# A change to a kernel

A Trainium2 kernel in raw Bass. Each change is traced through the code before it is run; then its result is given, and at the end why.

## The inputs

From the reference program:

~~~python
kernel_name = 'mk_cond_seq_d4_seqx_r4_3467d0'
~~~

The reference program's inputs, by name, type and shape:

~~~text
x: float32 [16, 256, 256]
cond_256: float32 [16, 64]
L0_cond_attn_gamma_w: float32 [256, 64]
L0_cond_attn_beta_w: float32 [256, 64]
L0_cond_W_q: float32 [256, 256]
L0_cond_W_k: float32 [256, 256]
L0_cond_W_v: float32 [256, 256]
L0_cond_W_o: float32 [256, 256]
L0_cond_attn_alpha_w: float32 [256, 64]
L0_cond_ffn_gamma_w: float32 [256, 64]
L0_cond_ffn_beta_w: float32 [256, 64]
L0_cond_gate_w: float32 [1024, 256]
L0_cond_hidden_w: float32 [1024, 256]
L0_cond_out_w: float32 [256, 1024]
L0_cond_out_b: float32 [256]
L0_cond_ffn_alpha_w: float32 [256, 64]
L1_cond_norm_w: float32 [256, 64]
L1_cond_up_w: float32 [2048, 256]
L1_cond_down_w: float32 [256, 1024]
L2_cond_Wd: float32 [128, 256]
L2_cond_bd: float32 [128]
L2_cond_Wu: float32 [256, 128]
L2_cond_bu: float32 [256]
L2_cond_Wdd: float32 [32768, 64]
L2_cond_bdd: float32 [32768]
L2_cond_Wdu: float32 [32768, 64]
L2_cond_bdu: float32 [32768]
L3_cond_weight: float32 [256]
L3_cond_bias: float32 [256]
L3_cond_lin_w: float32 [256, 64]
L3_cond_lin_b: float32 [256]
~~~

## The kernel

This version passes the check below. Parts that the changes do not touch are left out, as marked.

~~~python
from contextlib import ExitStack
import concourse.bass as bass
from concourse import mybir
F32 = mybir.dt.float32
F32R = mybir.dt.float32r
BF16 = mybir.dt.bfloat16
ALU = mybir.AluOpType
ACT = mybir.ActivationFunctionType
AX_X = mybir.AxisListType.X
P = 128
NB, T, D = 16, 256, 256
C = 64
DC = D // P
TT = T // P
H, DH = 16, 16
NPAIR = H // 2
F = 1024
# ... lines 18 to 29 left out
class Batch:
    def __init__(self, i, off=0):
        self.i, self.off = i, off
    def of(self, mul, add=0):
        return self.i * mul + (self.off * mul + add)
    def follows(self):
        return not isinstance(self.i, int) or self.i + self.off > 0
class Count:
    def __init__(self, sem, per=1):
        self.sem, self.per = sem, per
    def at(self, batch, k=None, back=0):
        return batch.of(self.per, (self.per if k is None else k) - back * self.per)
def known(eng, value):
    if not isinstance(value, int):
        eng.compute_val(value)
    return value
def build(nc, xT, condT, w_cond, w_qkvT, w_oT, w_ghT, w_outT, out_b, w_upT, w_downT,
          w_hyper, head_rows, adapt_w, adapt_b, bd, bu, ln_w, ln_b, lin_b, ident_in, out):
    with ExitStack() as ctx:
        def sb(name, shape, dt=F32, stack=ctx):
            return stack.enter_context(nc.sbuf_tensor(name, shape, dt))
        def sem(name, per=1):
            return Count(ctx.enter_context(nc.semaphore(name)), per)
        bank = [ctx.enter_context(nc.psum_tensor(f"bank{i}", [P, 512], F32)) for i in range(8)]
# ... lines 54 to 56 left out
        k_dram = nc.dram_tensor("k_dram", [H * DH, 2, T], F32, kind="Internal").ap()
# ... lines 58 to 67 left out
        cond_w = w_early[0:C, 0, :]
        w_down = w_early[:, 1, :]
# ... lines 70 to 73 left out
        up_lo = sb("up_lo", [P, DC, 2 * F], F32R)
        down = sb("down", [P, FC, D], BF16)
# ... lines 76 to 78 left out
        mean_w = sb("mean_w", [P, P])
        down_scale = sb("down_scale", [P, 1])
# ... lines 81 to 86 left out
        x_in = sb("x_in", [P, DC, T])
        x_res = sb("x_res", [P, DC, T])
        x1 = sb("x1", [P, DC, T])
        par_a1 = sb("par_a1", [P, 2, DC])
        par_a2 = sb("par_a2", [P, 3, DC])
        h1 = sb("h1", [P, DC, T])
        y1 = sb("y1", [P, T])
        k_stack = sb("k_stack", [P, H, T], F32R)
# ... lines 95 to 99 left out
        v_aug = sb("v_aug", [P, TT, H, 2 * DH])
# ... lines 101 to 115 left out
        with ExitStack() as st:
# ... lines 117 to 123 left out
            w_abs, w_mean, w_rec = (w_stats[:, i:i + 1] for i in range(3))
            ones = sb("ones", [P, P], stack=st)
# ... lines 126 to 139 left out
        raw = [(w_ghT[0:P, :], gh_hi[:, 0, :], gh_lo[:, 0, :]),
               (w_ghT[P:D, :], gh_hi[:, 1, :], gh_lo[:, 1, :]),
# ... lines 142 to 144 left out
               (w_upT[P:D, :], up_hi[:, 1, :], up_lo[:, 1, :])]
# ... lines 146 to 158 left out
        act_u = sb("act_u", [P, TT, F])
# ... lines 160 to 163 left out
        q_int = sb("q_int", [P, F], BF16)
        q_T = sb("q_T", [P, TT, FC, P], BF16)
        mlp_y = sb("mlp_y", [P, TT, D])
        x3 = sb("x3", [P, DC, T])
        adapt = sb("adapt", [P, 512])
        adapt_h = sb("adapt_h", [P, T])
        xc = sb("xc", [P, DC, T])
        sq4 = adapt[:].rearrange("p (c t) -> p c t", c=DC)
# ... lines 172 to 177 stand in the diff
        n2_act, n2_pe, n2_dve, n2_hi = sem("n2_act", DC + 2), sem("n2_pe"), sem("n2_dve", 7), sem("n2_hi")
        n3_act, n3_pe, n3_dve, n3_hi, n3_lo = sem("n3_act", 3), sem("n3_pe"), sem("n3_dve", 4), sem("n3_hi", DC), sem("n3_lo", DC)
        n4_act, n4_pe, n4_dve = sem("n4_act", 2), sem("n4_pe", 2), sem("n4_dve", 5)
        q_mm, k_mm, v_mm = sem("q_mm"), sem("k_mm"), sem("v_mm", TT)
# ... lines 182 to 194 left out
                                                     sem("x4_dve", 2))
        y4_ln, x5_pool = sem("y4_ln"), sem("x5_pool", 4)
        t_qT, t_down, t_y, t_yT, t_x3, t_ad, t_adh, t_au, t_mean, t_xc, t_sq, t_var, t_ln, t_guess, t_mul = (
            sem(n) for n in ("t_qT", "t_down", "t_y", "t_yT", "t_x3", "t_ad", "t_adh", "t_au", "t_mean", "t_xc", "t_sq", "t_var",
# ... lines 199 to 205 stand in the diff
        par_ready = sem("par_ready")
        tanh_act, table, ternary, abs_mm = sem("tanh_act"), sem("table"), sem("ternary"), sem("abs_mm")
        w_hi, w_lo = sem("w_hi"), sem("w_lo")
# ... lines 209 to 211 left out
        TABLE = 9 + 3 * DC
# ... lines 213 to 215 left out
        def rows(t):
            return t.rearrange("(c p) t -> p c t", p=P)
        def bat(b):
            return b.of(1)
        def batch_of(tensor, b):
            return tensor[bass.ds(bat(b), 1)].rearrange("o a b -> (o a) b")
        def cond_of(b, first, last):
            return cond_dram[:, bass.ds(bat(b), 1), first * DC:(last + 1) * DC].rearrange("p o k -> p (o k)")
# ... lines 224 to 229 stand in the diff
            run(Batch(2), Batch(1), Batch(0), Batch(3))
            with eng.Fori(3, NB - 1) as i:
                run(Batch(i), Batch(i, -1), Batch(i, -2), Batch(i, 1))
            run(Batch(NB - 1), Batch(NB - 2), Batch(NB - 3), None)
            drain(Batch(NB - 1), Batch(NB - 2))
        def maxima(c):
            return range(0, 3) if c == 0 else range(2 * c + 1, 2 * c + 3)
        def half(t):
            return slice(t * P, (t + 1) * P)
        def starts(b):
            return b is not None and not b.follows()
        with nc.Block() as block:
            @block.sync
            def _(sp):
                def load_x(b):
                    if b.follows():
                        sp.wait_ge(n1_dve.sem, n1_dve.at(b, back=1))
                    sp.dma_start(x_in[:], rows(batch_of(xT, b))).then_inc(x_in_dma.sem, 16)
                    sp.dma_start(par_a1[:].rearrange("p k c -> p (k c)"),
                                 cond_of(b, A_GAMMA, A_BETA)).then_inc(x_in_dma.sem, 16)
                def write_qk(b):
                    for x, dram in enumerate((q_dram, k_dram)):
# ... lines 252 to 258 stand in the diff
                        sp.dma_start(dram.rearrange("(t p) l n -> p t (l n)", p=P),
                                     qk_split[:, x].rearrange("p t l n -> p t (l n)").bitcast(F32)).then_inc(qk_dram_w.sem, 16)
                def stack_qk(b):
                    if b.follows():
                        sp.wait_ge(s_mm.sem, s_mm.at(b, back=1))
                    for a in range(2):
                        sp.dma_start(q_stack[64 * a + 63:64 * a + 64, :, :].bitcast(F32), zero_row).then_inc(stack_dma.sem, 16)
                    sp.wait_ge(qk_dram_w.sem, qk_dram_w.at(b))
                    for a in range(2):
                        even = slice(64 * a, 64 * a + 32, 2)
                        odd = slice(64 * a + 1, 64 * a + 32, 2)
                        third = slice(64 * a + 32, 64 * a + 64, 2)
# ... lines 271 to 284 stand in the diff
                        par_value = known(sp, n2_dve.at(b, back=1))
                        sp.wait_ge(x1_dve.sem, res_value)
                        sp.wait_ge(n2_dve.sem, par_value)
                    sp.dma_start(x_res[:], rows(batch_of(xT, b))).then_inc(x_res_dma.sem, 16)
                    sp.dma_start(par_a2[:].rearrange("p k c -> p (k c)"),
                                 cond_of(b, NEG_ALPHA, F_BETA)).then_inc(x_res_dma.sem, 16)
                def run(a, f, g, nxt):
# ... lines 292 to 300 left out
                    if g:
# ... lines 302 to 305 left out
                        else:
                            adapt_value = known(sp, au_mm.at(g, back=1))
                            par_value = known(sp, x5_pool.at(g, back=1))
# ... lines 309 to 314 left out
                        sp.dma_start(adapt[:, 256:512],
                                     delta_dram[:, bass.ds(g.of(1, NB), 1), :][0:P // 2]
                                     .rearrange("m o (q n) -> m (o q) n", n=D)).then_inc(adapt_dma.sem, 16)
                        sp.dma_start(par_g[:], cond_of(g, OFFSET, OFFSET))\
                            .then_inc(adapt_dma.sem, 16)
                    if a:
                        row_value = known(sp, max_row.at(a))
                        mm_value = known(sp, max_mm.at(a))
# ... lines 323 to 335 left out
                    if g:
                        sp.wait_ge(x5_pool.sem, x5_pool.at(g))
                        sp.dma_start(rows(batch_of(out, g)), xc[:]).then_inc(out_dma.sem, 16)
                def load_adapter(b):
# ... lines 340 to 345 left out
                    sp.dma_start(adapt[:, 256:512],
                                 delta_dram[:, bass.ds(b.of(1, NB), 1), :][0:P // 2]
                                 .rearrange("m o (q n) -> m (o q) n", n=D)).then_inc(adapt_dma.sem, 16)
                    sp.dma_start(par_g[:], cond_of(b, OFFSET, OFFSET))\
                        .then_inc(adapt_dma.sem, 16)
                def drain(f, g):
# ... lines 352 to 356 left out
                    sp.dma_start(rows(batch_of(out, g)), xc[:]).then_inc(out_dma.sem, 16)
                    load_adapter(f)
                    for t in range(TT):
                        sp.wait_ge(t_out.sem, DC * (t + 1))
                        sp.dma_start(rows(batch_of(out, f))[:, :, half(t)], xc[:, :, half(t)]).then_inc(out_dma.sem, 16)
                for c in range(DC):
                    sp.dma_start(x_in[:, c, :], rows(batch_of(xT, Batch(0)))[:, c, :]).then_inc(x_in_dma.sem, 16)
# ... lines 364 to 371 stand in the diff
                sp.wait_ge(init_dve.sem, 4)
                for a in range(2):
                    sp.dma_start(k_stack[64 * a + 63:64 * a + 64].rearrange("r (m a) n -> r a m n", a=2)[:, a].bitcast(F32),
                                 one_row).then_inc(init_dma.sem, 16)
                sp.dma_start(w_down.rearrange("p (c n) -> p c n", n=D), w_downT.rearrange("(c p) n -> p c n", p=P))\
                    .then_inc(down_in.sem, 16)
# ... lines 378 to 386 stand in the diff
                sp.wait_ge(table.sem, TABLE - 1)
# ... lines 388 to 393 stand in the diff
            @block.gpsimd
            def _(pool):
                def layer_out(b):
# ... lines 397 to 402 left out
                    for c in range(DC):
                        pool.tensor_scalar(xc[:, c, :], xc[:, c, :], neg_w2[:, c:c + 1], par_g[:, c:c + 1], ALU.mult, ALU.add)\
                            .then_inc(x5_pool.sem, 1)
                def sum_a(b):
                    pool.wait_ge(n1_act.sem, n1_act.at(b, 1))
                    pool.tensor_tensor(h1[:, 0, :], h1[:, 0, :], h1[:, 1, :], ALU.add).then_inc(n1_sum.sem, 1)
                def sum_g(b):
                    pool.wait_ge(n3_act.sem, n3_act.at(b, 1))
                    pool.tensor_tensor(sq3[:, 0, :], sq3[:, 0, :], sq3[:, 1, :], ALU.add).then_inc(n3_sum.sem, 1)
                def sum_x(b):
                    pool.wait_ge(x4_dve.sem, x4_dve.at(b))
                    pool.tensor_tensor(adapt_h[:], x3[:, 0, :], x3[:, 1, :], ALU.add).then_inc(n4_sum.sem, 1)
                def sum_square_x(b):
                    pool.wait_ge(n4_act.sem, n4_act.at(b, 1))
                    pool.tensor_tensor(sq4[:, 0, :], sq4[:, 0, :], sq4[:, 1, :], ALU.add).then_inc(n4_sum.sem, 1)
                def low_part(n, quarters=range(4)):
                    _, hi, lo = raw[n]
                    pool.wait_ge(w_hi.sem, n + 1)
                    for q in quarters:
                        part = slice(512 * q, 512 * (q + 1))
                        pool.tensor_tensor(lo[:, part], w_raw[:, n, part], hi[:, part].bitcast(F32), ALU.subtract)\
                            .then_inc(w_lo.sem, 1)
                def run(a, f, g, nxt):
# ... lines 426 to 444 left out
                    if g:
                        if starts(g):
                            pool.wait_ge(table.sem, TABLE)
# ... lines 448 to 450 left out
                        pool.tensor_tensor(adapt[:], adapt[:], adapt_base[:], ALU.add).then_inc(adapt_w_ready.sem, 1)
# ... lines 452 to 457 left out
                def adapter_weights(b):
                    pool.wait_ge(adapt_dma.sem, adapt_dma.at(b))
                    pool.tensor_tensor(adapt[:], adapt[:], adapt_base[:], ALU.add).then_inc(adapt_w_ready.sem, 1)
# ... lines 461 to 470 left out
                def hyper_load(n):
                    if n >= 4:
                        pool.wait_ge(hyper_mm.sem, n - 3 if n < EARLY else n - 1)
# ... lines 474 to 480 stand in the diff
                low_part(1)
                pool.wait_ge(max_dma.sem, max_dma.at(Batch(0)))
# ... lines 483 to 489 stand in the diff
            @block.tensor
            def _(pe):
                def mean(at, src):
                    for c in range(DC):
                        mm = pe.matmul(at, mean_w[:], src[:, c, :], start=(c == 0), stop=(c == DC - 1))
                    return mm
                def mean_of_sum(at, total):
                    return pe.matmul(at, mean_w[:], total, start=True, stop=True)
                def norm_a(b, summed=False):
                    pe.wait_ge(n1_act.sem, n1_act.at(b, 1))
                    if summed:
                        pe.wait_ge(n1_sum.sem, n1_sum.at(b, back=2))
                        mean_of_sum(bank[4][:, 0:T], h1[:, 0, :]).then_inc(n1_pe.sem, 1)
                    else:
                        mean(bank[4][:, 0:T], h1).then_inc(n1_pe.sem, 1)
                def project_qk(b, only=(0, 1), second=False):
                    pe.wait_ge(n1_dve.sem, n1_dve.at(b))
# ... lines 507 to 510 left out
                    for x, done in ((0, q_mm), (1, k_mm)):
                        if x not in only:
                            continue
                        for t in range(2):
                            for c in range(DC):
                                mm = pe.matmul(halves(x)[:, t, :], w_qkv[:, c, x * D + t * P:x * D + (t + 1) * P], h1[:, c, :],
                                               start=(c == 0), stop=(c == DC - 1))
                        mm.then_inc(done.sem, 1)
                def project_v(b, t):
                    pe.wait_ge(n1_dve.sem, n1_dve.at(b))
                    if t == 0 and b.follows():
                        pe.wait_ge(o_dve.sem, o_dve.at(b, 5, back=1))
                    for c in range(DC):
                        mm = pe.matmul(halves(2)[:, t, :], h1[:, c, t * P:(t + 1) * P], w_qkv[:, c, 2 * D:3 * D],
                                       start=(c == 0), stop=(c == DC - 1))
                    mm.then_inc(v_mm.sem, 1)
# ... lines 527 to 533 stand in the diff
                    if n == 1:
                        pe.wait_ge(qk_lo.sem, qk_lo.at(split, 2))
                    if n == 2:
                        pe.wait_ge(v_ready.sem, v_ready.at(b))
                    if n >= 3:
                        pe.wait_ge(max_red.sem, max_red.at(b, n - 2))
                    pe.matmul(bank[n % 3][:], q_stack[:, pair, qt * P:(qt + 1) * P],
                              k_stack[:, 2 * pair:2 * pair + 2, :], start=True, stop=True).then_inc(max_mm.sem, 1)
# ... lines 542 to 546 left out
                def scores(b, h, nxt=None):
# ... lines 548 to 552 left out
                    if h == 6 and nxt:
                        pe.wait_ge(n1_dve.sem, n1_dve.at(nxt, 4))
                    for k in range(TT):
                        mm = pe.matmul(halves(SCORE_BANKS[h])[:, k, :], k_stack[:, h, k * P:(k + 1) * P], q_stack[:, h // 2, :],
# ... lines 557 to 574 left out
                def norm_f(b):
                    if b.follows():
                        pe.wait_ge(g_dve.sem, g_dve.at(b, back=1))
                    for c in range(DC):
                        pe.wait_ge(n2_act.sem, n2_act.at(b, c + 1))
                        mm = pe.matmul(bank[4][:, 0:T], mean_w[:], h2[:, c, :], start=(c == 0), stop=(c == DC - 1))
                    mm.then_inc(n2_pe.sem, 1)
                def gate(b, c):
# ... lines 583 to 588 left out
                    for x in range(2):
                        n = 0
                        for w, h in ((gh_hi, h2_hi), (gh_lo, h2_hi), (gh_hi, h2_lo)):
                            for d in range(DC):
                                mm = pe.matmul(at[:, x, :], w[:, d, x * F + c * P:x * F + (c + 1) * P], h[:, d, :],
# ... lines 594 to 608 left out
                def drain_norm_g(b):
                    pe.wait_ge(n3_act.sem, n3_act.at(b, 1))
                    for t in range(TT):
                        for c in range(DC):
                            mm = pe.matmul(bank[3][:, t:t + 1], sq3[:, c, t * P:(t + 1) * P], mean_w[:, 0:1],
# ... lines 614 to 621 left out
                def norm_g(b, g=None):
# ... lines 623 to 627 left out
                    for t in range(TT):
                        mm = pe.matmul(bank[7][:, t:t + 1], sq3[:, 0, t * P:(t + 1) * P], mean_w[:, 0:1], start=True, stop=True)
# ... lines 630 to 702 left out
                def run(a, f, g, nxt):
                    if starts(f):
                        pe.wait_ge(abs_mm.sem, 1)
                        pe.wait_ge(ternary.sem, TERNARY)
# ... lines 707 to 709 left out
                        pe.wait_ge(small_in.sem, 16 * 6)
                    for c in range(FC + 2):
# ... lines 712 to 720 left out
                        if a and c == FC - 1:
                            if starts(a):
                                pe.wait_ge(small_in.sem, 16 * 6)
                            max_turn(a)
                        if nxt and f and c == FC:
                            pe.wait_ge(g_dve.sem, g_dve.at(f, 7))
                            norm_a(nxt, summed=True)
# ... lines 728 to 731 left out
                        if a and c == FC - 2:
                            max_scores(a, 15)
                        if starts(a) and c in (6, 8, 9):
# ... lines 735 to 742 stand in the diff
                    if a:
                        for h in range(3, 5):
                            scores(a, h)
# ... lines 746 to 771 left out
                    if a:
                        if starts(a):
                            pe.wait_ge(wo_in.sem, 16)
# ... lines 775 to 795 left out
                def tail_down(t):
                    pe.wait_ge(t_qT.sem, t + 1)
                    for c in range(FC):
                        mm = pe.matmul(bank[DOWN[t]][:, 0:D], q_T[:, t, c, :], down[:, c, :], start=(c == 0), stop=(c == FC - 1))
# ... lines 800 to 824 left out
                def drain(f, g):
# ... lines 826 to 856 left out
                    tail_adapter_down(f, 1)
                    tail_mean(0)
                    tail_adapter_up(1)
# ... lines 860 to 866 stand in the diff
                        for c in range(DC):
                            mm = pe.matmul(to[:, (m * DC + c) * NB:(m * DC + c + 1) * NB],
                                           cond_w[:, m * D + c * P:m * D + (c + 1) * P], cond_t[0:C, 0:NB],
                                           start=True, stop=True)
# ... lines 871 to 886 stand in the diff
                def square(dst, src, count):
                    act.activation(dst, src, ACT.Square).then_inc(count.sem, 1)
                def guess(y, bank_n, eps, count, b, k):
# ... lines 890 to 900 stand in the diff
                        act.wait_ge(n1_dve.sem, n1_dve.at(b, back=1))
                    guess(y1, 4, eps_rms, n1_act, b, 2)
                def split_qk(b, second=False):
                    if second:
                        act.wait_ge(qk_dram_w.sem, qk_dram_w.at(b, back=1))
# ... lines 906 to 910 left out
                def copy_v(b):
                    act.wait_ge(v_mm.sem, v_mm.at(b))
                    to = v_aug[:].rearrange("p k h w -> p (k h) w").rearrange("p (c a j) w -> p c a j w", a=2, j=4)
                    at = bank[2][:].rearrange("p (c a j r) -> p c a j r", a=2, j=4, r=DH)
                    for a in range(2):
                        act.activation(to[:, :, a, :, DH * a:DH * (a + 1)], at[:, :, a], ACT.Copy).then_inc(v_ready.sem, 1)
# ... lines 917 to 921 left out
                def exps(b, h):
                    act.wait_ge(s_mm.sem, s_mm.at(b, h + 1))
                    if h == 0:
                        act.wait_ge(qk_dram_w.sem, qk_dram_w.at(b if b.follows() else Batch(1)))
                    if h >= SLOTS:
                        act.wait_ge(pv_mm.sem, pv_mm.at(b, (h - SLOTS) // 4 + 1))
                    act.activation(probs[:, h % SLOTS], halves(SCORE_BANKS[h]), ACT.Exp, scale=float(H / D) ** 0.5).then_inc(s_exp.sem, 1)
# ... lines 929 to 933 left out
                def square_f(b):
# ... lines 935 to 937 left out
                    for c in range(DC):
                        act.wait_ge(x1_dve.sem, x1_dve.at(b, c + 1))
                        square(h2[:, c, :], x1[:, c, :], n2_act)
# ... lines 941 to 948 left out
                def bias_x1(b):
                    act.wait_ge(n2_dve.sem, n2_dve.at(b, 4))
                    act.wait_ge(par_f_dma.sem, par_f_dma.at(b))
                    for c in range(DC):
                        act.activation(x1[:, c, :], x1[:, c, :], ACT.Identity, bias=par_f[:, 1, c:c + 1]).then_inc(x1_bias.sem, 1)
# ... lines 954 to 963 left out
                def square_g(b):
# ... lines 965 to 967 left out
                    square(sq3[:], x2_new[:], n3_act)
# ... lines 969 to 995 left out
                def square_x(b):
                    act.wait_ge(n4_dve.sem, n4_dve.at(b, 2))
                    square(sq4, xc[:], n4_act)
# ... lines 999 to 1012 left out
                def raw_load(n):
                    src, dst = raw[n][0], w_raw[:, n, :]
                    if len(src.shape) == 3:
                        dst = dst.rearrange("p (c n) -> p c n", n=D)
                    act.dma_start(dst, src).then_inc(raw_in[n].sem, 16)
                def high_part(n):
                    act.wait_ge(raw_in[n].sem, 16)
                    if n >= 3:
                        act.wait_ge(cond_mm.sem, 2)
                        act.wait_ge(ternary.sem, TERNARY)
                    act.activation(raw[n][1], w_raw[:, n, :], ACT.Copy).then_inc(w_hi.sem, 1)
                def run(a, f, g, nxt):
# ... lines 1025 to 1028 left out
                    for c in range(FC + 1):
# ... lines 1030 to 1035 left out
                        if nxt and f and c == 1:
                            square_a(nxt)
# ... lines 1038 to 1044 left out
                    if nxt and f:
                        guess_a(nxt)
# ... lines 1047 to 1076 left out
                    if f:
                        guess_g(f)
                    if g:
                        guess_x(g)
# ... lines 1081 to 1087 stand in the diff
                        for s in range(4):
                            act.wait_ge(hyper_out[s].sem, 16 * NHY // 4)
                    if f:
                        act.preload_act_table_set("gelu_and_others")
# ... lines 1092 to 1145 left out
                act.wait_ge(x_in_dma.sem, 32)
                square(h1[:], x_in[:], n1_act)
                act.wait_ge(consts.sem, 4)
                guess_a(Batch(0))
                act.wait_ge(qkv_in.sem, 16)
                raw_load(0)
                raw_load(1)
# ... lines 1153 to 1166 stand in the diff
                whole(act, run, drain)
            @block.vector
            def _(dve):
                def newton(b, y, n, eps, count, k, to=None):
                    v = bank[n][:, 0:T]
                    dve.scalar_tensor_tensor(v, v, eps, y[:], ALU.add, ALU.mult).then_inc(count.sem, 1)
                    dve.wait_ge(count.sem, count.at(b, k + 1))
                    dve.tensor_tensor(v, v, y[:], ALU.mult).then_inc(count.sem, 1)
                    dve.wait_ge(count.sem, count.at(b, k + 2))
                    to = y[:] if to is None else to
                    dve.scalar_tensor_tensor(to, v, 3.0, y[:], ALU.subtract, ALU.mult).then_inc(count.sem, 1)
# ... lines 1178 to 1187 stand in the diff
                        dve.tensor_scalar(h1[:, c, :], h1[:, c, :], par_a1[:, 0, c:c + 1], par_a1[:, 1, c:c + 1],
                                          ALU.mult, ALU.add).then_inc(n1_dve.sem, 1)
                def low_qk(b, only=(0, 1)):
                    for x in only:
# ... lines 1192 to 1194 left out
                def row_max(b, n):
# ... lines 1196 to 1200 left out
                    dve.tensor_reduce(neg_max[:, qt, :, pair:pair + 1].rearrange("p a o -> p (a o)"), halves(n % 3), AX_X, ALU.max,
                                      negate=True).then_inc(max_red.sem, 1)
                def normalise(b, u, between=None):
                    k = 8 * u
                    even, odd = rows_of[:, 0:1], rows_of[:, 1:2]
# ... lines 1206 to 1212 left out
                    dve.tensor_scalar(den_raw[:], tile[:, 0, :], odd, None, ALU.mult).then_inc(o_dve.sem, 1)
                    dve.wait_ge(o_dve.sem, o_dve.at(b, k + 1))
                    dve.scalar_tensor_tensor(den_raw[:], tile[:, 1, :], even, den_raw[:], ALU.mult, ALU.add).then_inc(o_dve.sem, 1)
                    dve.wait_ge(o_dve.sem, o_dve.at(b, k + 2))
                    dve.tensor_copy(idle, eps_rms)
                    dve.stream_shuffle(den[:], den_raw[:], [(DH + i) % 32 for i in range(32)]).then_inc(o_dve.sem, 1)
                    dve.tensor_scalar(num, tile[:, 0, :], even, None, ALU.mult).then_inc(o_dve.sem, 1)
                    dve.wait_ge(o_dve.sem, o_dve.at(b, k + 4))
                    dve.scalar_tensor_tensor(num, tile[:, 1, :], odd, num, ALU.mult, ALU.add).then_inc(o_dve.sem, 1)
# ... lines 1222 to 1232 left out
                def residual_1(b, chunks=range(DC)):
# ... lines 1234 to 1236 left out
                    for c in chunks:
                        dve.wait_ge(wo_mm.sem, wo_mm.at(b, c + 1))
                        dve.scalar_tensor_tensor(x1[:, c, :], bank[WO_BANKS[c]][:, 0:T], par_a2[:, 0, c:c + 1], x_res[:, c, :],
                                                 ALU.mult, ALU.add).then_inc(x1_dve.sem, 1)
                def norm_f(b):
                    dve.wait_ge(n2_act.sem, n2_act.at(b))
                    newton(b, y2, 4, EPS_RMS, n2_dve, 0, to=bank[4][:, 0:T])
                def scaled_f(b):
                    dve.tensor_tensor(h2[:], x1[:], wide(bank[4][:, 0:T]), ALU.mult).then_inc(n2_dve.sem, 1)
                    dve.wait_ge(n2_dve.sem, n2_dve.at(b, 4))
                    for c in range(DC):
                        dve.tensor_scalar(h2[:, c, :], h2[:, c, :], par_a2[:, 1, c:c + 1], par_a2[:, 2, c:c + 1],
                                          ALU.mult, ALU.add).then_inc(n2_dve.sem, 1)
# ... lines 1250 to 1260 left out
                def residual_2(b):
# ... lines 1262 to 1267 left out
                    for c in range(DC):
                        dve.scalar_tensor_tensor(x2_new[:, c, :], halves(3)[:, c, :], par_f[:, 0, c:c + 1], x1[:, c, :],
                                                 ALU.mult, ALU.add).then_inc(x2_dve.sem, 1)
                def norm_g(b, at=7):
                    v = bank[at][:, 0:TT]
                    dve.wait_ge(n3_act.sem, n3_act.at(b))
                    dve.scalar_tensor_tensor(v, v, EPS_RMS, y3[:], ALU.add, ALU.mult).then_inc(n3_dve.sem, 1)
# ... lines 1275 to 1294 left out
                def quantise_max(b, t):
                    dve.wait_ge(u_dve.sem, u_dve.at(b, UC * t + UC))
                    m = slice(t, t + 1)
                    dve.tensor_reduce(q_max[:, m], act_u[:, t], AX_X, ALU.max, apply_absolute_value=True).then_inc(q_dve.sem, 1)
                def quantise_factors(b, t):
                    m, k = slice(t, t + 1), 7 * t
# ... lines 1301 to 1305 left out
                    dve.reciprocal(q_scale[:, m], q_clip[:, m]).then_inc(q_dve.sem, 1)
                    dve.tensor_scalar(q_back[:, m], q_clip[:, m], down_scale[:], 1.0 / 127.0, ALU.mult, ALU.mult)\
# ... lines 1308 to 1310 left out
                def quantise_round(b, t):
                    m, k = slice(t, t + 1), 7 * t
                    dve.wait_ge(q_dve.sem, q_dve.at(b, k + 5))
                    dve.tensor_scalar(act_u[:, t], act_u[:, t], q_scale[:, m], MAGIC, ALU.mult, ALU.add).then_inc(q_dve.sem, 1)
# ... lines 1315 to 1335 left out
                def residual_3(b):
# ... lines 1337 to 1340 left out
                    dve.tensor_tensor(x3[:], halves(6), x2[:], ALU.add).then_inc(x3_dve.sem, 1)
                def relu(b):
# ... lines 1343 to 1345 left out
                    dve.tensor_scalar(adapt_h[:], bank[7][:, 0:T], bd_c[:], 0.0, ALU.add, ALU.max).then_inc(ad_h.sem, 1)
                def residual_4(b):
                    dve.wait_ge(au_mm.sem, au_mm.at(b))
                    for c in range(DC):
                        dve.scalar_tensor_tensor(x3[:, c, :], halves(6)[:, c, :], bu_c[:, c:c + 1], x3[:, c, :], ALU.add, ALU.add)\
# ... lines 1351 to 1360 left out
                    newton(b, y4, 6, EPS_LN, n4_dve, 2)
                def hyper_evict(n):
                    dve.wait_ge(hyper_mm.sem, n + 1)
# ... lines 1364 to 1369 stand in the diff
                    for n in range(4):
                        part = slice(512 * n, 512 * (n + 1))
                        dve.wait_ge(ternary.sem, 4 + 3 * n)
                        dve.tensor_scalar(w_part[:], w_down[:, part], w_rec, MAGIC, ALU.mult, ALU.add).then_inc(ternary.sem, 1)
                        dve.wait_ge(ternary.sem, 5 + 3 * n)
                        dve.tensor_scalar(w_part[:], w_part[:], MAGIC, 1.0, ALU.subtract, ALU.min).then_inc(ternary.sem, 1)
                        dve.wait_ge(ternary.sem, 6 + 3 * n)
                        dve.tensor_scalar(down_all[:, part], w_part[:], -1.0, None, ALU.max).then_inc(ternary.sem, 1)
                def run(a, f, g, nxt):
                    if starts(f):
                        dve.wait_ge(consts.sem, 6)
                        dve.wait_ge(ternary.sem, TERNARY)
# ... lines 1382 to 1397 left out
                    if nxt and f:
                        norm_a(nxt)
                    if g:
                        scaled_y(g)
                    if nxt and f:
                        scaled_a(nxt)
# ... lines 1404 to 1442 left out
                def tail_qT(t):
                    dve.wait_ge(qT_mm.sem, qT_mm.at(Batch(NB - 1), t + 1))
                    dve.tensor_scalar(q_T[:, t].rearrange("p c n -> p (c n)"), bank[TURN[t]][:].bitcast(BF16), -128.0, None, ALU.max)\
                        .then_inc(t_qT.sem, 1)
                def tail_y(t):
                    dve.wait_ge(t_down.sem, t + 1)
                    dve.tensor_scalar(mlp_y[:, t, :], bank[DOWN[t]][:, 0:D], q_back[:, t:t + 1], None, ALU.mult).then_inc(t_y.sem, 1)
                def tail_x3(t):
                    dve.wait_ge(t_yT.sem, t + 1)
                    dve.tensor_tensor(x3[:, :, half(t)], bank[TURN[t]][:, 0:D].rearrange("p (c n) -> p c n", n=P),
                                      x2_new[:, :, half(t)], ALU.add).then_inc(t_x3.sem, 1)
                def tail_relu(t):
                    dve.wait_ge(t_ad.sem, t + 1)
                    dve.tensor_scalar(adapt_h[:, half(t)], bank[DOWN[t]][:, 0:P], bd_c[:], 0.0, ALU.add, ALU.max)\
                        .then_inc(t_adh.sem, 1)
                def tail_x4(t):
                    dve.wait_ge(t_au.sem, t + 1)
                    for c in range(DC):
                        dve.scalar_tensor_tensor(x3[:, c, half(t)], bank[TURN[t]][:, c * P:(c + 1) * P], bu_c[:, c:c + 1],
                                                 x3[:, c, half(t)], ALU.add, ALU.add).then_inc(t_x4.sem, 1)
# ... lines 1463 to 1469 left out
                def tail_norm(t):
                    v, y = bank[TURN[t]][:, 0:P], y4[:, half(t)]
                    dve.wait_ge(t_guess.sem, t + 1)
                    dve.scalar_tensor_tensor(v, v, EPS_LN, y, ALU.add, ALU.mult).then_inc(t_newton.sem, 1)
# ... lines 1474 to 1528 left out
                dve.memset(mean_w[:], 1.0 / D).then_inc(consts.sem, 1)
                dve.memset(ones[:], 1.0).then_inc(consts.sem, 1)
                dve.memset(eps_rms, EPS_RMS).then_inc(consts.sem, 1)
                dve.memset(eps_ln, EPS_LN).then_inc(consts.sem, 1)
                dve.memset(q_stack[:].bitcast(F32), 0.0).then_inc(init_dve.sem, 1)
                dve.memset(zero_row, 0.0).then_inc(init_dve.sem, 1)
                dve.memset(one_row, 1.0).then_inc(init_dve.sem, 1)
                dve.memset(v_aug[:], 1.0).then_inc(init_dve.sem, 1)
# ... lines 1537 to 1553 stand in the diff
                dve.tensor_scalar(par[:, NEG_ALPHA], src[:, 2], -1.0, None, ALU.mult).then_inc(table.sem, 1)
                dve.tensor_scalar(par[:, F_GAMMA], src[:, 3], -0.5, None, ALU.mult).then_inc(table.sem, 1)
                dve.tensor_copy(par[:, F_BETA], src[:, 4]).then_inc(table.sem, 1)
                dve.tensor_scalar(par[:, L1_SCALE], src[:, 6], 1.0, None, ALU.add).then_inc(table.sem, 1)
                dve.tensor_copy(par[:, F_ALPHA], src[:, 5]).then_inc(table.sem, 1)
                for c in range(DC):
                    dve.tensor_scalar(tanh_t[:, c, :], tanh_t[:, c, :], ln_b_c[:, c:c + 1], ln_w_c[:, c:c + 1],
                                      ALU.add, ALU.mult).then_inc(table.sem, 1)
                dve.wait_ge(table.sem, 7 + DC)
                for c in range(DC):
                    dve.tensor_scalar(par[:, ALPHA_B, c, :], par[:, F_ALPHA, c, :], out_b_c[:, c:c + 1], None,
                                      ALU.mult).then_inc(table.sem, 1)
                    dve.tensor_scalar(par[:, OFFSET, c, :], tanh_t[:, c, :], ln_b_c[:, c:c + 1], None, ALU.add)\
                        .then_inc(table.sem, 1)
                dve.wait_ge(table.sem, 7 + 3 * DC)
                dve.tensor_copy(par_t[:].rearrange("p b k c -> p k c b"), par[:]).then_inc(table.sem, 1)
                dve.wait_ge(small_in.sem, 16 * 6)
                dve.wait_ge(table.sem, TABLE - 1)
                dve.scalar_tensor_tensor(adapt_base[:], adapt_bias[:], 0.1, adapt_base[:], ALU.mult, ALU.add)\
# ... lines 1573 to 1589 stand in the diff
def kernel(**inputs):
    import numpy as np
    import concourse.bacc as bacc
    from concourse.bass_utils import run_bass_kernel_spmd
    v = {k: np.asarray(a) for k, a in inputs.items()}
    t = lambda name: v[name].T
    wdd = v["L2_cond_Wdd"].reshape(BN, D, C).transpose(2, 1, 0).reshape(C, D * BN)
    wdu = v["L2_cond_Wdu"].reshape(D, BN, C).transpose(2, 1, 0).reshape(C, D * BN)
    def chunked(a):
        return a.reshape(DC, P, BN).transpose(1, 0, 2).reshape(P, DC * BN)
    arrays = {
        "xT": v["x"].transpose(0, 2, 1),
        "condT": t("cond_256"),
        "w_cond": np.concatenate([t(n) for n in (
# ... lines 1604 to 1606 left out
        "w_oT": t("L0_cond_W_o").reshape(DC, 2, 4, DH, D).transpose(0, 2, 1, 3, 4).reshape(D, D),
        "head_rows": np.stack([(np.arange(P) // DH + 1) % 2, np.arange(P) // DH % 2], axis=1).astype(np.float32),
# ... lines 1609 to 1615 left out
        "adapt_b": np.concatenate([chunked(v["L2_cond_bdd"].reshape(BN, D).T), v["L2_cond_bdu"].reshape(D, BN).T], axis=1),
# ... lines 1617 to 1630 left out
~~~

## The check

Each version is built for the chip and then run in the instruction-level simulator with its race detector on. The run must end, and the outputs must be finite and agree with the reference within bounds. A version can fail by a data race, a semaphore race, a deadlock, NaN or inf, wrong values, a read of memory that it has not written, or a refusal by the build. The simulator fills memory that was never written with NaN and refuses most reads of bytes that still belong to an earlier tile.

## Change 1, to the kernel above

~~~diff
--- before.py
+++ after.py
@@ -172,6 +172,7 @@
         y4 = sb("y4", [P, T])
         x_in_dma, x_res_dma = sem("x_in_dma", 32), sem("x_res_dma", 32)
         qk_dram_w, stack_dma = sem("qk_dram_w", 32), sem("stack_dma", 16 * 14)
+        first_k_dma, x_ahead = sem("first_k_dma"), sem("x_ahead")
         max_dma = sem("max_dma", 32)
         par_f_dma, adapt_dma, out_dma = sem("par_f_dma", 16), sem("adapt_dma", 64), sem("out_dma", 16)
         n1_act, n1_pe, n1_dve = sem("n1_act", 3), sem("n1_pe"), sem("n1_dve", 6)
@@ -199,7 +200,7 @@
                              "t_ln", "t_guess", "t_mul"))
         t_x4, t_newton, t_out = sem("t_x4", DC), sem("t_newton", 3), sem("t_out", DC)
         TURN, DOWN = (0, 2), (1, 4)
-        cond_in, vec_in, small_in, qkv_in, wo_in = sem("cond_in"), sem("vec_in"), sem("small_in"), sem("qkv_in"), sem("wo_in")
+        cond_in, cond_late, vec_in, small_in, qkv_in, wo_in = sem("cond_in"), sem("cond_late"), sem("vec_in"), sem("small_in"), sem("qkv_in"), sem("wo_in")
         raw_in = [sem(f"raw_in{i}") for i in range(NRAW)]
         down_in, cond_mm, cond_out, init_dma = sem("down_in"), sem("cond_mm"), sem("cond_out"), sem("init_dma")
         blank, consts, init_dve, init_pool = sem("blank"), sem("consts"), sem("init_dve"), sem("init_pool")
@@ -224,6 +225,15 @@
         def hyper_store(eng, n):
             eng.dma_start(delta_dram[4 * n:4 * n + 4].rearrange("g r n -> (g r) n"), hyper_s[n % 4])\
                 .then_inc(hyper_out[n % 4].sem, 16)
+        def stack_k(eng, count):
+            for a in range(2):
+                even = slice(64 * a, 64 * a + 32, 2)
+                odd = slice(64 * a + 1, 64 * a + 32, 2)
+                third = slice(64 * a + 32, 64 * a + 64, 2)
+                for rows_at, part in ((even, 0), (odd, 0), (third, 1)):
+                    src = k_dram[:, part].rearrange("(m a r) n -> a r m n", a=2, r=DH)[a]
+                    to = k_stack[rows_at].rearrange("r (m a) n -> r a m n", a=2)[:, a]
+                    eng.dma_start(to.bitcast(F32), src).then_inc(count.sem, 16)
         def whole(eng, run, drain):
             run(Batch(0), None, None, Batch(1))
             run(Batch(1), Batch(0), None, Batch(2))
@@ -252,7 +262,7 @@
                         hi_value = known(sp, qk_hi.at(b, x + 1))
                         lo_value = known(sp, qk_lo.at(b, x + 1))
                         if b.follows():
-                            left_value = known(sp, stack_dma.at(b, back=1))
+                            left_value = known(sp, stack_dma.at(b, 16 * 8, back=1))
                             sp.wait_ge(stack_dma.sem, left_value)
                         sp.wait_ge(qk_hi.sem, hi_value)
                         sp.wait_ge(qk_lo.sem, lo_value)
@@ -271,14 +281,8 @@
                         for rows_at, part in ((even, 0), (odd, 1), (third, 0)):
                             src = q_dram[:, part].rearrange("(m a r) n -> a r m n", a=2, r=DH)[a]
                             sp.dma_start(q_stack[rows_at].bitcast(F32), src).then_inc(stack_dma.sem, 16)
-                    for a in range(2):
-                        even = slice(64 * a, 64 * a + 32, 2)
-                        odd = slice(64 * a + 1, 64 * a + 32, 2)
-                        third = slice(64 * a + 32, 64 * a + 64, 2)
-                        for rows_at, part in ((even, 0), (odd, 0), (third, 1)):
-                            src = k_dram[:, part].rearrange("(m a r) n -> a r m n", a=2, r=DH)[a]
-                            to = k_stack[rows_at].rearrange("r (m a) n -> r a m n", a=2)[:, a]
-                            sp.dma_start(to.bitcast(F32), src).then_inc(stack_dma.sem, 16)
+                    if b.follows():
+                        stack_k(sp, stack_dma)
                 def load_res(b):
                     if b.follows():
                         res_value = known(sp, x1_dve.at(b, back=1))
@@ -364,8 +368,11 @@
                 sp.wait_ge(blank.sem, 1)
                 sp.dma_start(cond_t[0:C, 0:NB], condT).then_inc(cond_in.sem, 16)
                 sp.dma_start(cond_t[C:P, NB:2 * NB], condT).then_inc(cond_in.sem, 16)
-                sp.dma_start(cond_w, w_cond).then_inc(cond_in.sem, 16)
+                sp.dma_start(cond_w[:, 0:2 * D], w_cond[:, 0:2 * D]).then_inc(cond_in.sem, 16)
                 sp.dma_start(w_qkv[:], w_qkvT.rearrange("(c p) n -> p c n", p=P)).then_inc(qkv_in.sem, 16)
+                for c in range(DC):
+                    sp.dma_start(x1[:, c, :], rows(batch_of(xT, Batch(1)))[:, c, :]).then_inc(x_ahead.sem, 16)
+                sp.dma_start(cond_w[:, 2 * D:], w_cond[:, 2 * D:]).then_inc(cond_late.sem, 16)
                 for dst, src in ((ln_w_c[:], ln_w), (lin_b_c, lin_b), (ln_b_c, ln_b), (out_b_c, out_b)):
                     sp.dma_start(dst, src).then_inc(vec_in.sem, 16)
                 sp.wait_ge(init_pool.sem, 2)
@@ -378,9 +385,6 @@
                 for dst, src in ((ident, ident_in), (rows_of, head_rows), (bd_c, bd), (bu_c, bu), (adapt_base, adapt_w), (adapt_bias, adapt_b)):
                     sp.dma_start(dst[:], src).then_inc(small_in.sem, 16)
                 sp.dma_start(w_o[:], w_oT.rearrange("(c p) n -> p c n", p=P)).then_inc(wo_in.sem, 16)
-                sp.wait_ge(n1_dve.sem, n1_dve.at(Batch(0)))
-                for c in range(DC):
-                    sp.dma_start(x_in[:, c, :], rows(batch_of(xT, Batch(1)))[:, c, :]).then_inc(x_in_dma.sem, 16)
                 sp.wait_ge(init_dma.sem, 32)
                 write_qk(Batch(0))
                 stack_qk(Batch(0))
@@ -388,6 +392,7 @@
                 sp.dma_start(cond_dram,
                              par_t[:].rearrange("p b k c -> p b (k c)")).then_inc(cond_out.sem, 16)
                 sp.wait_ge(cond_out.sem, 16)
+                sp.wait_ge(first_k_dma.sem, 16 * 6)
                 write_qk(Batch(1))
                 whole(sp, run, drain)
                 sp.wait_ge(out_dma.sem, 16 * (NB + 1))
@@ -474,7 +479,11 @@
                     pool.dma_start(hyper[slot(n)][:], w_hyper[:, n * HYW:(n + 1) * HYW]).then_inc(hyper_in[slot(n)].sem, 16)
                 pool.memset(pool_idle, 0.0).then_inc(init_pool.sem, 1)
                 pool.memset(k_stack[:].bitcast(F32), 0.0).then_inc(init_pool.sem, 1)
-                pool.wait_ge(stack_dma.sem, stack_dma.at(Batch(0)))
+                pool.wait_ge(init_dma.sem, 32)
+                pool.wait_ge(qk_dram_w.sem, qk_dram_w.at(Batch(0)))
+                stack_k(pool, first_k_dma)
+                pool.wait_ge(stack_dma.sem, stack_dma.at(Batch(0), 16 * 8))
+                pool.wait_ge(first_k_dma.sem, 16 * 6)
                 for n in range(3):
                     hyper_load(n)
                 low_part(0)
@@ -483,7 +492,7 @@
                 for n in range(3, EARLY):
                     hyper_load(n)
                 low_part(2)
-                pool.wait_ge(stack_dma.sem, stack_dma.at(Batch(1)))
+                pool.wait_ge(stack_dma.sem, stack_dma.at(Batch(1), 16 * 8))
                 for n in range(EARLY, EARLY + 2):
                     hyper_load(n)
                 whole(pool, run, drain)
@@ -527,7 +536,9 @@
                 def max_scores(b, n):
                     pair, qt = n // 2, n % 2
                     if n == 0:
-                        pe.wait_ge(stack_dma.sem, stack_dma.at(b))
+                        pe.wait_ge(stack_dma.sem, stack_dma.at(b, 16 * 8))
+                        if starts(b):
+                            pe.wait_ge(first_k_dma.sem, 16 * 6)
                     split = b if b.follows() else Batch(1)
                     if n == 0:
                         pe.wait_ge(qk_lo.sem, qk_lo.at(split, 1))
@@ -735,8 +746,14 @@
                             hyper_product((6, 8, 9).index(c))
                         if starts(f) and c != FC:
                             hyper_product(EARLY + min(c, FC))
+                    if starts(a):
+                        pe.wait_ge(table.sem, TABLE - 1)
+                        pe.wait_ge(ternary.sem, 1)
+                        pe.matmul(bank[5][:, 0:1], ones[:], w_abs, start=True, stop=True).then_inc(abs_mm.sem, 1)
                     if a:
                         for h in range(0, 3):
+                            if starts(a) and h == 2:
+                                pe.wait_ge(ternary.sem, 2)
                             scores(a, h)
                     if g:
                         mlp_down(g, 1)
@@ -860,7 +877,11 @@
                     tail_var(0)
                     tail_mean(1)
                     tail_var(1)
+                def keep_busy(n):
+                    for _ in range(n):
+                        pe.matmul(bank[2][:, 0:P], mean_w[:], mean_w[:], start=True, stop=True)
                 pe.wait_ge(consts.sem, 4)
+                keep_busy(6)
                 norm_a(Batch(0))
                 def cond_products(kinds, to):
                     for m in kinds:
@@ -871,16 +892,15 @@
                     mm.then_inc(cond_mm.sem, 1)
                 pe.wait_ge(cond_in.sem, 48)
                 cond_products((0, 1), bank[3])
+                keep_busy(8)
                 pe.wait_ge(qkv_in.sem, 16)
                 project_qk(Batch(0))
                 project_v(Batch(0), 0)
                 project_v(Batch(0), 1)
+                norm_a(Batch(1))
+                pe.wait_ge(cond_late.sem, 16)
                 cond_products(range(2, 8), bank[5])
-                norm_a(Batch(1))
                 project_qk(Batch(1), second=True)
-                pe.wait_ge(table.sem, TABLE - 1)
-                pe.wait_ge(ternary.sem, 1)
-                pe.matmul(bank[5][:, 0:1], ones[:], w_abs, start=True, stop=True).then_inc(abs_mm.sem, 1)
                 whole(pe, run, drain)
             @block.scalar
             def _(act):
@@ -890,11 +910,13 @@
                     act.activation(y[:], bank[bank_n][:, 0:T], ACT.Ln, bias=eps).then_inc(count.sem, 1)
                     act.wait_ge(count.sem, count.at(b, k))
                     act.activation(y[:], y[:], ACT.Exp, scale=-0.5).then_inc(count.sem, 1)
-                def square_a(b):
-                    act.wait_ge(x_in_dma.sem, x_in_dma.at(b))
-                    if b.follows():
-                        act.wait_ge(v_mm.sem, v_mm.at(b, back=1))
-                    square(h1[:], x_in[:], n1_act)
+                def square_a(b, x=x_in):
+                    if x is x1:
+                        act.wait_ge(x_ahead.sem, 16 * DC)
+                    else:
+                        act.wait_ge(x_in_dma.sem, x_in_dma.at(b, back=1))
+                    act.wait_ge(v_mm.sem, v_mm.at(b, back=1))
+                    square(h1[:], x[:], n1_act)
                 def guess_a(b):
                     act.wait_ge(n1_pe.sem, n1_pe.at(b))
                     if b.follows():
@@ -1081,7 +1103,7 @@
                     if a:
                         guess_f(a)
                     if starts(a):
-                        act.wait_ge(stack_dma.sem, stack_dma.at(nxt))
+                        act.wait_ge(stack_dma.sem, stack_dma.at(nxt, 16 * 8))
                         raw_load(3)
                         raw_load(4)
                     if starts(f):
@@ -1153,14 +1175,14 @@
                 split_qk(Batch(0))
                 act.wait_ge(init_dve.sem, 4)
                 copy_v(Batch(0))
-                square_a(Batch(1))
+                square_a(Batch(1), x1)
+                guess_a(Batch(1))
                 act.wait_ge(cond_mm.sem, 2)
                 act.wait_ge(vec_in.sem, 64)
                 for c in range(DC):
                     act.activation(tanh_t[:, c, :], bank[5][:, (14 + c) * NB:(15 + c) * NB], ACT.Tanh,
                                    bias=lin_b_c[:, c:c + 1]).then_inc(tanh_act.sem, 1)
                 act.preload_act_table_set("natural_log_exp_and_others")
-                guess_a(Batch(1))
                 high_part(0)
                 split_qk(Batch(1), second=True)
                 high_part(1)
@@ -1178,10 +1200,10 @@
                     dve.wait_ge(count.sem, count.at(b, k + 3))
                 def wide(y):
                     return y.rearrange("p (o t) -> p o t", o=1).broadcast_to([P, DC, T])
-                def norm_a(b):
+                def norm_a(b, x=x_in):
                     dve.wait_ge(n1_act.sem, n1_act.at(b))
                     newton(b, y1, 4, EPS_RMS, n1_dve, 0, to=bank[4][:, 0:T])
-                    dve.tensor_tensor(h1[:], x_in[:], wide(bank[4][:, 0:T]), ALU.mult).then_inc(n1_dve.sem, 1)
+                    dve.tensor_tensor(h1[:], x[:], wide(bank[4][:, 0:T]), ALU.mult).then_inc(n1_dve.sem, 1)
                 def scaled_a(b):
                     dve.wait_ge(n1_dve.sem, n1_dve.at(b, 4))
                     for c in range(DC):
@@ -1364,6 +1386,14 @@
                     dve.wait_ge(hyper_out[n % 4].sem, 16 * (n // 4))
                     dve.tensor_scalar(hyper_s[n % 4], bank[6 + n % 2][:], 0.1, None, ALU.mult).then_inc(hyper_ev_dve.sem, 1)
                 def ternary_down():
+                    dve.wait_ge(down_in.sem, 16)
+                    dve.tensor_reduce(w_abs, w_down, AX_X, ALU.add, apply_absolute_value=True).then_inc(ternary.sem, 1)
+                    dve.wait_ge(abs_mm.sem, 1)
+                    dve.tensor_scalar(w_mean, bank[5][:, 0:1], 1.0 / (F * D), 1e-5, ALU.mult, ALU.max).then_inc(ternary.sem, 1)
+                    dve.wait_ge(ternary.sem, 2)
+                    dve.reciprocal(w_rec, w_mean).then_inc(ternary.sem, 1)
+                    dve.wait_ge(ternary.sem, 3)
+                    dve.reciprocal(down_scale[:], w_rec).then_inc(ternary.sem, 1)
                     w_part = adapt_bias
                     dve.wait_ge(table.sem, TABLE)
                     down_all = down[:].rearrange("p c n -> p (c n)")
@@ -1537,17 +1567,20 @@
                 dve.wait_ge(consts.sem, 4)
                 first = bank[3][:, 0:4 * NB].rearrange("p (m c b) -> p m c b", m=2, c=DC)
                 src = bank[5][:, 0:16 * NB].rearrange("p (m c b) -> p m c b", m=8, c=DC)
+                norm_a(Batch(0))
                 dve.wait_ge(cond_mm.sem, 1)
                 dve.tensor_scalar(par[:, A_GAMMA], first[:, 0], -0.5, None, ALU.mult).then_inc(table.sem, 1)
                 dve.tensor_copy(par[:, A_BETA], first[:, 1]).then_inc(table.sem, 1)
                 dve.wait_ge(table.sem, 2)
                 dve.tensor_copy(par_a1[:], par[:, A_GAMMA:A_BETA + 1, :, 0]).then_inc(par_ready.sem, 1)
                 dve.wait_ge(par_ready.sem, 1)
-                norm_a(Batch(0))
                 scaled_a(Batch(0))
                 low_qk(Batch(0))
                 dve.wait_ge(n1_dve.sem, n1_dve.at(Batch(0)))
                 dve.tensor_copy(par_a1[:], par[:, A_GAMMA:A_BETA + 1, :, 1]).then_inc(par_ready.sem, 1)
+                norm_a(Batch(1), x1)
+                dve.wait_ge(par_ready.sem, 2)
+                scaled_a(Batch(1))
                 dve.wait_ge(vec_in.sem, 64)
                 dve.wait_ge(cond_mm.sem, 2)
                 dve.wait_ge(tanh_act.sem, DC)
@@ -1573,17 +1606,6 @@
                     .then_inc(table.sem, 1)
                 dve.tensor_copy(ident_bf[:], ident[:]).then_inc(consts.sem, 1)
                 dve.scalar_tensor_tensor(neg_w2[:], ln_w_c[:], -0.5, ln_w_c[:], ALU.mult, ALU.mult).then_inc(consts.sem, 1)
-                dve.wait_ge(par_ready.sem, 2)
-                norm_a(Batch(1))
-                scaled_a(Batch(1))
-                dve.wait_ge(down_in.sem, 16)
-                dve.tensor_reduce(w_abs, w_down, AX_X, ALU.add, apply_absolute_value=True).then_inc(ternary.sem, 1)
-                dve.wait_ge(abs_mm.sem, 1)
-                dve.tensor_scalar(w_mean, bank[5][:, 0:1], 1.0 / (F * D), 1e-5, ALU.mult, ALU.max).then_inc(ternary.sem, 1)
-                dve.wait_ge(ternary.sem, 2)
-                dve.reciprocal(w_rec, w_mean).then_inc(ternary.sem, 1)
-                dve.wait_ge(ternary.sem, 3)
-                dve.reciprocal(down_scale[:], w_rec).then_inc(ternary.sem, 1)
                 low_qk(Batch(1))
                 whole(dve, run, drain)
 _OUT = (NB, D, T)
~~~

### Trace

1. Hunks in order.
- New semaphores `first_k_dma`, `x_ahead` and `cond_late`.
- New helper `stack_k`: six k DMAs on a given queue and count.
- `write_qk` waits on `stack_dma` at 16*8 of the previous batch.
- `stack_qk` issues the k DMAs only if `b.follows()`.
- `cond_w` load is split at column 2*D. x of batch 1 goes to `x1`, and its load into `x_in` is gone.
- sp waits for `first_k_dma` 96 before `write_qk(Batch(1))`.
- Pool issues the first k stack, and its waits use 16*8.
- `max_scores` n == 0 waits on 16*8, plus `first_k_dma` for batch 0.
- The `abs_mm` matmul (bank 5, `ones`, `w_abs`) moves into PE's first `run`, with a `ternary` 2 wait before scores 2.
- `keep_busy` matmuls go to bank 2. `norm_a(Batch(1))` precedes the late condition products.
- `square_a` and DVE `norm_a` take a source, and x_in counts drop by one batch. `guess_a(Batch(1))` runs before tanh.
- The w_abs/w_mean/w_rec/down_scale steps move into `ternary_down`. DVE's `norm_a` and `scaled_a` of batches 0 and 1 move earlier.

2. `stack_dma` has per = 224. Batch 0 now posts 2 zero rows + 6 q = 8 DMAs, 128. Batch 1 posts 2 + 6 + 6 = 14, total 352. `at(Batch(0), 128)` = 128 and `at(Batch(1), 128)` = 224 + 128 = 352. Batch 15: 15*224 + 128 = 3488, equal to 128 + 15*224. `write_qk(Batch(1))` with back=1 waits for 128, and batch 2 for 352. Every printed wait is a full total.
Can batch 1 increments meet the 128 waits? `stack_qk` of batch 1 first waits for `s_mm.at(b, back=1)`, so PE has finished batch 0's scores. Pool's 128 wait may be late only if Pool itself is late; sp's path to `write_qk(Batch(1))` needs `first_k_dma`, which Pool issues before that wait. All 128 increments already precede PE's first `max_scores`, so a later value cannot replace one of them. Closed.

3. First k stack. Who orders Pool's `memset(k_stack)` before its DMA? sp waits `init_pool` 2, then issues the one_row DMAs to `init_dma`; Pool waits `init_dma` 32. That includes memset completion. One_row writes rows 63 and 127; `third` is 32..62 step 2 (and 96..126), `even` 0..30, `odd` 1..31. They are disjoint.
The source: Pool waits `qk_dram_w` 32, one DMA for q and one for k. Only batch 0 can have posted them, because sp waits `first_k_dma` 96 before `write_qk(Batch(1))`. That same wait protects k_dram from overwrite.
The operands are F32 on both sides through `bitcast(F32)`, with no cast and no transpose, in 3-D patterns whose partition step is only in dim 0. This is legal from GpSimd. Each DMA has 16*8 runs of 1 KiB, 128 data pieces, which is small. Six DMAs give 96.

4. Could this cycle? Pool needs `write_qk(Batch(0))`, which needs `qk_hi` and `qk_lo` of batch 0, from ACT `split_qk(Batch(0))` and DVE `low_qk(Batch(0))`. Neither needs Pool beyond `init_pool`. PE does not wait for Pool before `project_qk(Batch(0))`. No cycle.

5. `x1` as staging. sp writes both chunks, 32 on `x_ahead`; ACT waits `16 * DC` = 32. DVE reads `x1` in `norm_a(Batch(1), x1)` after `n1_act.at(Batch(1))` = 6, posted by ACT after its square. `residual_1(Batch(0))` writes `x1` later on DVE. The read's completion is waited for by `scaled_a`: `n1_dve.at(b, 4)` = 10. The ACT read is ordered through `n1_act`. Closed.

6. x_in counts. Batch 0 posts 32. `load_x(Batch(2))` brings 64, and `square_a(Batch(2))` waits at(b, back=1) = 64. In the loop, `Batch(i, 1)` gives 32i + 32, for b = i + 1 exactly 32b. `load_x(Batch(2))` waits `n1_dve` 12, so both `x_in` and `par_a1` are free. The load of batch 2 in sp's `run` stands in left-out lines, but its own count is consistent.

7. Batch 1 norm by hand. PE finishes `project_v(Batch(0), 1)`, `v_mm` = 2. ACT squares into `h1`, `n1_act` 4. PE `norm_a(Batch(1))` writes bank 4; DVE's batch 0 accesses there ended before `n1_dve` 6, which PE had waited for. `n1_pe` 2, then ACT `guess_a` waits `n1_dve` 6, which frees y1, and brings `n1_act` to 6. DVE Newton, `n1_dve` 10, `par_ready` 2, then `scaled_a` to 12. The second `par_a1` copy waits `n1_dve` 6 first. `project_qk(Batch(1))` waits 12. Tanh needs `cond_mm` 2, which PE reaches after a norm that needs only the earlier ACT square. No cycle.
DVE batch 0: `norm_a` now precedes `cond_mm` 1, but needs only `n1_act` 3. `scaled_a(Batch(0))` still follows `par_ready` 1.

8. Condition weights. `cond_in` is still three DMAs, 48. Products 0 and 1 read columns 0..511, the first half. Kinds 2..7 read from 512 on, after `cond_late` 16. Full cover.

9. `keep_busy` reads `mean_w`, ready by `consts` 4, and writes bank 2 columns 0..127. The next user is `project_v` with start=True on the same engine. The Trainium skill (PSUM page) says MATMULs complete in program order, and start clears bits before overwriting, so no residue accumulates. ACT reads bank 2 only after `v_mm` 2. Products 0 and 1 are in bank 3, complete single groups. Closed.

10. The moved `abs_mm`. PE used to wait `table` TABLE - 1 before `whole`. Does any PE write now reach bank 3 or 5 under DVE's table reads? PE's first `max_scores` waits `qk_lo.at(Batch(1), 1)`, produced by `low_qk(Batch(1))`, after all table work on DVE. Table counts: 2 + 5 + 2 + 4 + 1 = 14 = TABLE - 1, unchanged. `cond_products` in bank 5 were read by ACT before `tanh_act`, which DVE waited for. So the matmul on bank 5 column 0 is safe.
`ternary` still counts 1, 2, 3, 4 and then 4 + 3n, so TERNARY stays. `w_early` part 1 is read after `down_in` 16; `high_part` for n >= 3 still waits TERNARY.
`ones` belongs to `st`, whose space later tensors reuse. The printed reusers such as `act_u` are written from batch 0's feed-forward in `run(Batch(1), ...)`, where PE and DVE wait for TERNARY first. `x3` and `adapt` come later still. `w_rec`, a column of the same `w_stats`, was already live this long. Nothing printed collides.

11. Does `ternary_down` on DVE meet PE? DVE waits `abs_mm` 1; PE issues it after the whole `c` loop, and PE then waits `ternary` 2 before `scores(a, 2)`. This holds if the call lies after batch 0's row maxima and before DVE waits for head outputs. Its call stands in left-out lines, so this remains the open place. The printed lines show only that it must end before `starts(f)` in the next run. The reduce itself needs only `down_in`.
The bank 5 read by `w_mean` is finished at `ternary` 2; the wait stands before head 2. Whether heads 0 and 1 avoid bank 5 rests on `SCORE_BANKS`, which is not printed. No printed line contradicts it.

12. Weighing. All printed counts match, the early k stack is ordered on both sides, and `x1` is free when borrowed. The largest remaining risk is a DVE/PE cycle from the placement of `ternary_down`, then bank 5 under scores 0 and 1. Neither is shown by a printed line. The riskiest new access is Pool's write of `k_stack` from `k_dram`, closed by `pool.wait_ge(init_dma.sem, 32)`, the `qk_dram_w` wait and sp's `first_k_dma` wait. The forecast is a pass.

Verdict before the run: it passes the check (chance of passing: 77 in 100).

### Result

The version passed the check. It also gave the right result on a Trainium2 chip.

## Why change 1 passed

A near version failed with a semaphore race:

~~~text
SemaphoreRace: SP (I-59) increments semaphore 100:x_in_dma from 32 to 48 and is not ordered after Activation (I-3140)'s wait for it >= 32, which can be met by SP (I-52) (incremented it to 16), SP (I-53) (incremented it to 32) and also by SP (I-53) (incremented it to 32) and this update: on hardware the wait may pass after either.
~~~

From that version to this one:

~~~diff
--- before.py
+++ after.py
@@ -173,5 +173,5 @@
         x_in_dma, x_res_dma = sem("x_in_dma", 32), sem("x_res_dma", 32)
         qk_dram_w, stack_dma = sem("qk_dram_w", 32), sem("stack_dma", 16 * 14)
-        first_k_dma = sem("first_k_dma")
+        first_k_dma, x_ahead = sem("first_k_dma"), sem("x_ahead")
         max_dma = sem("max_dma", 32)
         par_f_dma, adapt_dma, out_dma = sem("par_f_dma", 16), sem("adapt_dma", 64), sem("out_dma", 16)
@@ -265,6 +265,4 @@
                             left_value = known(sp, stack_dma.at(b, 16 * 8, back=1))
                             sp.wait_ge(stack_dma.sem, left_value)
-                        if starts(Batch(b.i, b.off - 1)) if isinstance(b.i, int) else False:
-                            sp.wait_ge(first_k_dma.sem, 16 * 6)
                         sp.wait_ge(qk_hi.sem, hi_value)
                         sp.wait_ge(qk_lo.sem, lo_value)
@@ -374,5 +372,5 @@
                 sp.dma_start(w_qkv[:], w_qkvT.rearrange("(c p) n -> p c n", p=P)).then_inc(qkv_in.sem, 16)
                 for c in range(DC):
-                    sp.dma_start(x1[:, c, :], rows(batch_of(xT, Batch(1)))[:, c, :]).then_inc(x_in_dma.sem, 16)
+                    sp.dma_start(x1[:, c, :], rows(batch_of(xT, Batch(1)))[:, c, :]).then_inc(x_ahead.sem, 16)
                 sp.dma_start(cond_w[:, 2 * D:], w_cond[:, 2 * D:]).then_inc(cond_late.sem, 16)
                 for dst, src in ((ln_w_c[:], ln_w), (lin_b_c, lin_b), (ln_b_c, ln_b), (out_b_c, out_b)):
@@ -395,4 +393,5 @@
                              par_t[:].rearrange("p b k c -> p b (k c)")).then_inc(cond_out.sem, 16)
                 sp.wait_ge(cond_out.sem, 16)
+                sp.wait_ge(first_k_dma.sem, 16 * 6)
                 write_qk(Batch(1))
                 whole(sp, run, drain)
@@ -913,7 +912,9 @@
                     act.activation(y[:], y[:], ACT.Exp, scale=-0.5).then_inc(count.sem, 1)
                 def square_a(b, x=x_in):
-                    act.wait_ge(x_in_dma.sem, x_in_dma.at(b))
-                    if b.follows():
-                        act.wait_ge(v_mm.sem, v_mm.at(b, back=1))
+                    if x is x1:
+                        act.wait_ge(x_ahead.sem, 16 * DC)
+                    else:
+                        act.wait_ge(x_in_dma.sem, x_in_dma.at(b, back=1))
+                    act.wait_ge(v_mm.sem, v_mm.at(b, back=1))
                     square(h1[:], x[:], n1_act)
                 def guess_a(b):
~~~

The easiest place to break was the early load of batch 1's x. It now leaves sp before batch 0 is normalised, while ACT may still be at `act.wait_ge(x_in_dma.sem, 32)`.

The line that keeps it right is `.then_inc(x_ahead.sem, 16)`, with its own wait `act.wait_ge(x_ahead.sem, 16 * DC)`, 32. The next printed increment of `x_in_dma` is then in `load_x(Batch(2))`, after `n1_dve` 12. That count follows ACT's batch 0 wait through `n1_act`. `x_in_dma.at(b, back=1)` gives 64 for batch 2, the exact total.

The near version put the `x1` loads on `x_in_dma`. Its message has I-59 raising that semaphore from 32 to 48, unordered with ACT's wait for 32. The third increment of that semaphore is the first `x1` chunk, after batch 0's two chunks (I-52 and I-53), and the only printed ACT wait for 32 is batch 0's. The rule behind the message: an increment that a wait did not count must be ordered after that wait or after the increments that the wait counted, and I-59 is ordered after neither. The Trainium skill's DMA page gives the hardware side: DMAs in flight on one semaphore can fill each other's counts before the data lands. The near version on a chip: not run.

Before the change, `sp.wait_ge(n1_dve.sem, n1_dve.at(Batch(0)))` held batch 1's load back. The `first_k_dma` wait also changed. The near version's condition selects `Batch(1)` but also `Batch(0)`, because `Batch(0, -1).follows()` is false. There `write_qk(Batch(0))` would wait for Pool's k stack, which itself waits for `qk_dram_w` of batch 0. That is a cycle by the code, which the message does not report and which the passing version also removes.

The trace in hindsight. The forecast was right. Steps 5 to 7 decided it: `x_ahead` reaches 32, batch 2 waits for 64, and `load_x(Batch(2))` waits for `n1_dve` 12. They checked totals and buffers, but never asked whether the `x1` loads could meet ACT's batch 0 wait.
Step 1 is false in "`norm_a` and `scaled_a` of batches 0 and 1 move earlier": `scaled_a(Batch(0))` stays after the `par_ready` 1 wait. Step 8 is false in "columns 0..511, the first half": eight kinds of 256 make 2048 columns, so a quarter.
Step 11 rested on left-out lines, the call of `ternary_down` and `SCORE_BANKS`. The pass settles in the simulator that neither deadlocks nor collides there, and the chip run gave right values.

To carry over. When a prefetch moves ahead of the wait that used to hold it back, check that its increments are ordered after each wait for an earlier load on the same semaphore, or after the increments that the wait counts, even if every total is exact; a separate semaphore for the load in flight removes that overlap.
